# A change to a kernel

A Trainium2 kernel in Tile. Each change is traced through the code before it is run; then its result is given, and at the end why.

## The inputs

From the reference program:

~~~python
kernel_name = 'mk_conv_attn_hybrid_d2_conv_nchw128_340f67'
~~~

The reference program's inputs, by name, type and shape:

~~~text
x: float32 [8, 128, 64, 64]
L0_conv_W_in: float32 [128, 512]
L0_conv_conv_w: float32 [256, 2]
L0_conv_conv_b: float32 [256]
L0_conv_W_x: float32 [256, 40]
L0_conv_W_dt: float32 [8, 256]
L0_conv_b_dt: float32 [256]
L0_conv_A_log: float32 [256, 16]
L0_conv_D: float32 [256]
L0_conv_W_out: float32 [256, 128]
L0_conv_gn_gamma: float32 [128]
L0_conv_gn_beta: float32 [128]
L1_attn_W1: float32 [256, 16]
L1_attn_b1: float32 [16]
L1_attn_w2: float32 [16, 1]
L1_attn_b2: float32 [1]
L1_ffn_gate_w: float32 [64, 128]
L1_ffn_gate_b: float32 [64]
L1_ffn_weight1: float32 [64, 129, 512]
L1_ffn_weight2: float32 [64, 513, 128]
~~~

## The kernel

This version passes the check below. Parts that the changes do not touch are left out, as marked.

~~~python
from contextlib import ExitStack
import concourse.bass as bass
import concourse.tile as tile
from concourse import mybir
from concourse.bass import ds, ts
from concourse.masks import make_identity
from concourse._compat import with_exitstack
F32 = mybir.dt.float32
AF = mybir.ActivationFunctionType
ALU = mybir.AluOpType
AX = mybir.AxisListType
P = 128
CH = 512
NS = 16
# ... lines 15 to 52 left out
):
    nc = tc.nc
    B = x.shape[0]
    L = x.shape[2] * x.shape[3]
    NCH = L // CH
# ... lines 58 to 106 left out
    for at, lo, hi in ((0, DTR, DTR + NS), (32, DTR + NS, DTR + 2 * NS), (64, 0, DTR), (96, 0, DTR)):
        nc.sync.dma_start(wx[:, :, at : at + hi - lo], W_x[:, lo:hi].rearrange("(h p) m -> p h m", p=P))
# ... lines 109 to 131 left out
    with (
        tc.tile_pool(name="prep", bufs=1) as prep,
        tc.tile_pool(name="prep_psum", bufs=1, space=bass.MemoryType.PSUM) as pp,
    ):
# ... lines 136 to 166 left out
        for base, (lo, hi) in zip((0, 64, 96), GROUPS):
            for k in range(hi - lo):
                bits = spread[:, lo + k, base : base + (1 << (hi - lo))].rearrange("p (h t l) -> p h t l", t=2, l=1 << k)
# ... lines 170 to 202 left out
    def mamba(mw, small, psum):
# ... lines 204 to 324 left out
        def sums(c, h):
# ... lines 326 to 340 left out
        def store(c):
# ... lines 342 to 347 left out
            ch[c] = {key: v for key, v in ch[c].items() if key[0] == "hs"} | {"o": o}
# ... lines 349 to 433 left out
        for p in range(NC + NCH + 7):
# ... lines 435 to 438 left out
            def on(c, step, *args):
                if c is not None:
# ... lines 441 to 463 left out
            on(c4, sums, 0)
            on(c3, scan, 2)
            on(c3, outputs, 2)
            on(c4, sums, 1)
            on(c3, others)
            on(c3, vanish)
            on(c2, rounded)
            on(c8, tokens)
            on(c4, gated)
            on(c7, turn)
            on(c1, silu_x)
            on(c1, gate)
            if p < NC + 3:
                on(c5, normal)
            elif p == NC + 3:
                for c in range(NC - NCH, NC):
                    normal(c)
            on(c1, silu_z)
            if p <= NC + 3:
                nc.scalar.preload_act_table_set(LOG_EXP)
            on(c7, taken)
            on(c8, turn_back)
            on(c9, vectors)
            on(c4, back)
            on(c2, inputs)
            on(c4, store)
    def attend(aw, small, ap):
        tiles = []
        for b in range(B):
            for ic in range(NCH):
                d = NQ * ic
                row = [[(jb, 0, CH, 0)] for jb in range(d + 1)]
                row.insert(0 if ic % 2 else d + 1, [(d + 2, 2 * P, 2 * P, 2 * P)])
                row.append([(d + 1, P, 3 * P, P), (d + 3, 3 * P, P, 0)])
                tiles += [(b, ic, pieces) for pieces in row]
        per = len(tiles) // B
        U, V, tok, tt, lnf = {}, {}, {}, {}, {}
        den, num, av, mix, sums, m = {}, {}, {}, {}, {}, {}
        def off(i):
            return min(at for _, _, _, at in tiles[i][2])
        def rounds(cur, nxt):
            parts = [(i, which) for i, which in ((nxt, 0), (cur, 1)) if i is not None]
            for i, which in parts:
                s = "DN"[which]
                (den, num)[which][i] = (
                    ap.tile([P, 2, CH], F32, tag=f"{s}12", name=f"{s}12_{i}"),
                    ap.tile([P, CH], F32, tag=f"{s}0", name=f"{s}0_{i}"),
                )
            for g, ab, rows, k in ((1, 1, 0, 32), (2, 1, 64, 32), (0, 0, 0, 64)):
                for i, which in parts:
                    b, ic, pieces = tiles[i]
                    r = slice(rows + k * which, rows + k * (which + 1))
                    t12, t0 = (den, num)[which][i]
                    for jb, q, n, at in pieces:
                        nc.tensor.matmul(
                            t12[:, g - 1, at : at + n] if g else t0[:, at : at + n],
                            lhsT=V[b, jb // NQ][r, ab, ts(jb % NQ, P)],
                            rhs=U[b, ic][r, ab, q : q + n],
                            start=True,
                            stop=True,
                        )
        def room(k):
            mix[k] = aw.tile([P, 4, CH], F32, tag="mix", bufs=4, name=f"mix{k + 2}")
        def inverses(k, nxt, last):
            x = mix[k]
            if nxt is not None:
                lo = off(nxt)
                d12, d0 = den.pop(nxt)
                nc.scalar.activation(x[:, 1:3, lo:], d12[:, :, lo:], AF.Ln)
                nc.scalar.activation(x[:, 0, lo:], d0[:, lo:], AF.Ln)
            if nxt is not None and last is not None and off(nxt) == off(last):
                nc.scalar.activation(x[:, :, lo:], x[:, :, lo:], AF.Exp, scale=-1.0)
            else:
                if nxt is not None:
                    nc.scalar.activation(x[:, :3, lo:], x[:, :3, lo:], AF.Exp, scale=-1.0)
                if last is not None:
                    lo = off(last)
                    nc.scalar.activation(x[:, 3, lo:], x[:, 3, lo:], AF.Exp, scale=-1.0)
        def ratios(k):
            lo = off(k)
# ... lines 544 to 550 stand in the diff
                if jb >= NQ * ic:
                    e = mix[k + 1][:, 3, ds(at, P)]
# ... lines 553 to 560 stand in the diff
            if first:
                av[0] = ap.tile([P, CH], F32, tag="av", name=f"av{k}")
            for jb, q, n, at in pieces:
                nc.tensor.matmul(
                    av[0][:, q : q + n],
                    lhsT=tok[b, jb // NQ][:, jb % NQ, :],
                    rhs=mix[k + 1][:, 3, at : at + n],
# ... lines 568 to 577 stand in the diff
            st = small.tile([P, NQ, 6], F32, tag="st", name=f"st{n}")
            mv = small.tile([P, NQ, 2], F32, tag="lmv", name=f"lmv{n}")
            rs = small.tile([P, NQ], F32, tag="rs", name=f"rs{n}")
            for q in range(NQ):
                nc.vector.bn_stats(st[:, q, :], src[:, q, :])
            yield "v"
            for q in range(NQ):
                nc.vector.bn_aggr(mv[:, q, :], st[:, q, :])
            nc.vector.tensor_scalar(rs, mv[:, :, 1], EPS, None, ALU.add)
            yield "v"
            nc.scalar.activation(rs, rs, AF.Ln)
            nc.scalar.activation(rs, rs, AF.Exp, scale=-0.5)
            yield "v"
            for q in range(NQ):
                nc.vector.tensor_scalar(
                    dst[:, q, :], src[:, q, :], mv[:, q, 0:1], rs[:, q : q + 1], ALU.subtract, ALU.mult
                )
        def transposed(n, src, dst):
            yield "p"
            pb = bank(f"pb{n}")
            for q in range(NQ):
                nc.tensor.transpose(pb[:, ts(q, P)], src[:, q, :], ident)
            yield "v"
            nc.vector.tensor_copy(dst, pb)
        def bring(b, g):
            n = f"{b}_{g}"
            c = b * NCH + g
            u = U[b, g] = aw.tile([P, 2, CH], F32, tag="U", bufs=4, name=f"U{n}")
            v = V[b, g] = aw.tile([P, 2, CH], F32, tag="V", bufs=NCH + 1, name=f"V{n}")
            queues = (nc.scalar, nc.gpsimd) if c == 0 else (nc.sync, nc.sync)
            for ab, to, at, k in ((1, 0, 64, 32), (1, 64, 96, 32), (0, 0, 0, 64)):
                for which in range(2):
                    rows = slice(to + k * which, to + k * (which + 1))
                    queues[0].dma_start(u[rows, ab, :], uv_dram[c][0, at : at + k, :])
                    queues[1].dma_start(v[rows, ab, :], uv_dram[c][1 + which, at : at + k, :])
            t = tt[b, g] = aw.tile([P, NQ, P], F32, tag="tt", bufs=6, name=f"tt{n}")
            k = tok[b, g] = aw.tile([P, NQ, P], F32, tag="tok", bufs=NCH + 1, name=f"tok{n}")
            for r, dst in enumerate((t, k)):
                nc.sync.dma_start(dst.rearrange("p q c -> p (q c)"), k_dram[c][r])
        def finish(b, ic):
            n = f"{b}_{ic}"
            t = tt[b, ic]
            yield "v"
            for half in range(2):
                yield "p"
                pt = bank(f"pav{n}_{half}")[:, : 2 * (P + 1)].rearrange("p (q c) -> p q c", c=P + 1)
                for q in range(2):
                    nc.tensor.matmul(
                        pt[:, q, :], lhsT=sums[b, ic][:, ts(2 * half + q, P)], rhs=back, start=True, stop=True
                    )
                yield "v"
                rd = small.tile([P, 2], F32, tag="rd", name=f"rd{n}_{half}")
                nc.vector.tensor_scalar(rd, pt[:, :, P], tiny, None, ALU.add)
                nc.vector.reciprocal(rd, rd)
                for q in range(2):
                    k = 2 * half + q
                    nc.vector.scalar_tensor_tensor(
                        t[:, k, :], pt[:, q, :P], rd[:, q : q + 1], t[:, k, :], ALU.mult, ALU.add
                    )
            nc.sync.dma_start(t_dram[b][:, ts(ic, CH)], t.rearrange("p q c -> p (q c)"))
            sums.pop((b, ic))
            routing.append(route(b, ic))
            if ic == NCH - 1:
                routing.append(choose(b))
        def route(b, g):
            n = f"{b}_{g}"
            yield "v"
            if g == 0:
                m[b] = (
                    aw.tile([NE, L], F32, tag="m", name=f"m{b}"),
                    small.tile([NE, NCH, TOPK], F32, tag="cand", name=f"cand{b}"),
                )
            f = lnf[b, g] = aw.tile([P, NQ, P], F32, tag="lnf", bufs=NCH + 1, name=f"lnf{n}")
            yield from normalise(f"f{n}", tt.pop((b, g)), f)
            x = aw.tile([P, CH], F32, tag="xT", bufs=2, name=f"xf{n}")
            yield from transposed(f"f{n}", f, x)
            yield "p"
            pl = bank(f"pl{n}")
            nc.tensor.matmul(pl[:NE, :], lhsT=gwT, rhs=x, start=True, stop=True)
            yield "v"
# ... lines 658 to 660 left out
        def choose(b):
# ... lines 662 to 678 left out
            for h in range(NCH // 2):
                part = w[:, ts(h, 2 * CH)]
                nc.scalar.activation(part, part, AF.Exp, bias=mx[:, 0:1], accum_out=z[:, h : h + 1])
                for g in (2 * h, 2 * h + 1):
                    yield "v"
                    part = w[:, ts(g, CH)]
                    rest = aw.tile([NE, CH], F32, tag="rest", bufs=2, name=f"rest{n}_{g}")
# ... lines 686 to 695 left out
            if b == B - 1:
                mts = []
                for g, tag in enumerate(("D0", "N0", "av", "ms")):
# ... lines 699 to 702 left out
                    mT = aw.tile([P, 8, NE], F32, tag="mT", bufs=2, name=f"mT{n}_{g}")
                    (nc.scalar.copy if g % 2 else nc.vector.tensor_copy)(mT, pm)
                    mts.append(mT)
# ... lines 706 to 710 left out
            for g in range(NCH // 2):
# ... lines 712 to 716 left out
                mT = aw.tile([P, 8, NE], F32, tag="mT", bufs=2, name=f"mT{n}_{g}")
# ... lines 718 to 745 left out
        def halves(tag, bufs, name):
            return [aw.tile([P, 2, CH], F32, tag=tag, bufs=bufs, name=f"{name}_{i}") for i in range(2)]
        def fetch(g):
            if g % 6 == 5:
                first = [aw.tile([P, CH], F32, tag="tok", bufs=NCH + 1, name=f"wa{g}_{j}") for j in range(4)]
                second = [aw.tile([P, CH], F32, tag="tok", bufs=NCH + 1, name=f"wb{g}_{j}") for j in range(4)]
# ... lines 752 to 754 left out
            else:
                whole = aw.tile([P, 4, CH], F32, tag="mix", bufs=4, name=f"wa{g}")
# ... lines 757 to 763 left out
        def stand(g):
            pick = aw.tile([NE, 4, 32], F32, tag="pick", bufs=4, name=f"pick{g}")
            one = ident[:NE, :NE].rearrange("e (j g) -> e j g", g=NE // 4)[:, :, g]
            nc.gpsimd.tensor_copy(pick, one.unsqueeze(2).to_broadcast([NE, 4, 32]))
            vecs = aw.tile([P, 4, 4, B], F32, tag="vecs", bufs=2, name=f"vecs{g}")
# ... lines 769 to 773 left out
        def hidden(g):
# ... lines 775 to 784 left out
            hid = hids[g] = aw.tile([P, NH, P], F32, tag="hid", bufs=2, name=f"hid{g}")
            nc.scalar.activation(hid.rearrange("m h p -> m p h"), ph.rearrange("m (p h) -> m p h", h=NH), AF.Gelu)
        def turned(g):
# ... lines 788 to 791 left out
            hids[g] = aw.tile([P, NH, P], F32, tag="hidT", bufs=2, name=f"hidT{g}")
            nc.vector.tensor_copy(hids[g].rearrange("p h m -> p (h m)"), pt)
        def outs(g):
            po = ap.tile([P, CH], F32, tag=("av", "ms")[g % 2], name=f"po_e{g}")[:, :P]
# ... lines 796 to 801 left out
                        lhsT=hid[:, h, ts(j, 32)],
                        rhs=second[j][:, ts(h, P)],
                        start=False,
                        stop=h == NH - 1,
                    )
            if g % 4 == 0:
                outs4[0] = aw.tile([P, 4, P], F32, tag="lnf", bufs=NCH + 1, name=f"oall{g}")
            nc.vector.tensor_copy(outs4[0][:, g % 4, :], po)
            if g % 4 == 3:
                for j in range(4):
                    nc.gpsimd.dma_start(
                        oe_dram[:, NE // 4 * j + g - 3 : NE // 4 * j + g + 1, :], outs4[0][32 * j : 32 * j + B, :, :]
                    )
            if g == NE // 4 - 1:
                oe[0] = aw.tile([P, B, P], F32, tag="oe", name="oe")
                for half in range(2):
                    nc.gpsimd.dma_start(oe[0][64 * half : 64 * half + NE], oe_dram.rearrange("b e o -> e b o"))
        def gather(b):
            t, w = [], []
            for h in range(2):
                t.append(aw.tile([P, 4, CH], F32, tag="mix", bufs=4, name=f"tb{b}_{h}"))
                nc.sync.dma_start(t[h].rearrange("p k c -> p (k c)"), t_dram[b][:, ts(h, L // 2)])
                w.append(aw.tile([P, 2, CH], F32, tag="V", bufs=NCH + 1, name=f"mb{b}_{h}"))
                for half in range(2):
                    nc.sync.dma_start(
                        w[h][64 * half : 64 * half + NE].rearrange("e k c -> e (k c)"),
                        m_dram[b][:, ts(2 * half + h, 2 * CH)],
                    )
            return t, w
        def scatter(b, t, w):
            for u in range(2):
                r = [aw.tile([P, 2, CH], F32, tag="U", bufs=4, name=f"rb{b}_{u}_{half}") for half in range(2)]
                for k in range(2):
                    if k:
                        pf = [ap.tile([P, CH], F32, tag=tag, name=f"pf{b}_{u}_{tag}") for tag in ("D0", "N0")]
                    else:
                        pf = [
                            ap.tile([P, 2, CH], F32, tag=tag, name=f"pf{b}_{u}_{tag}")[:, 0, :]
                            for tag in ("D12", "N12")
                        ]
                    for half in range(2):
                        rows = slice(64 * half, 64 * half + NE)
                        nc.tensor.matmul(
                            pf[half], lhsT=oe[0][rows, b, :], rhs=w[u][rows, k, :], start=True, stop=False
                        )
                    for half in range(2):
                        for q in range(NQ):
                            nc.tensor.matmul(
                                pf[half][:, ts(q, P)],
                                lhsT=t[half][:, 2 * u + k, ts(q, P)],
                                rhs=ident,
                                start=False,
                                stop=q == NQ - 1,
                            )
                    nc.scalar.copy(r[0][:, k, :], pf[0])
                    nc.vector.tensor_copy(r[1][:, k, :], pf[1])
                for half in range(2):
                    nc.gpsimd.dma_start(
                        outf[b, :, ts(2 * half + u, 2 * CH)], r[half].rearrange("p k c -> p (k c)")
                    )
        def verdict():
            yield "v"
            most = small.tile([P, 1], F32, tag="most", name="most")
            nc.vector.tensor_reduce(most, faded.rearrange("p c h -> p (c h)"), AX.X, ALU.add)
            yield "p"
            total = bank("fade_total")
            nc.tensor.matmul(total[:1, :1], lhsT=most, rhs=ones[:, 0:1], start=True, stop=True)
            yield "v"
            flag = small.tile([1, 1], F32, tag="flag", name="fade_flag")
            nc.vector.tensor_scalar(flag, total[:1, :1], 0.0, None, ALU.is_equal)
            nc.vector.tensor_copy(flag_i, flag)
        finishing, routing = [], [verdict()]
        waits = {}
        def upcoming(lane):
            while lane:
                if id(lane[0]) not in waits:
                    waits[id(lane[0])] = next(lane[0], None)
                if waits[id(lane[0])] is not None:
                    return waits[id(lane[0])]
                del waits[id(lane[0])]
# ... lines 882 to 892 stand in the diff
        nc.scalar.preload_act_table_set(LOG_EXP)
        for g in range(3):
            bring(0, g)
        lanes = [finishing, routing]
        n = len(tiles)
        weighed = []
        for i in range(-2, n + 3):
            cur = i if 0 <= i < n else None
            nxt = i + 2 if i + 2 < n else None
            last = i - 1 if 0 <= i - 1 < n else None
            if 0 <= i < n:
                b, at = divmod(i, per)
                for more, g in begin.get(at, []):
                    if b + more < B:
                        bring(b + more, g)
            if i == -2:
# ... lines 909 to 929 stand in the diff
        nc.sync.dma_start(wb2, weight2[:, NH * P, :])
        rounds_ = NE // 4
# ... lines 932 to 939 stand in the diff
            if g < rounds_:
                if g + 1 < rounds_:
                    stand(g + 1)
                hidden(g)
            if 0 <= g - 1 < rounds_:
                turned(g - 1)
            if g >= 2:
                outs(g - 2)
                if g + 4 < rounds_:
                    fetch(g + 4)
        for b in range(2):
            ready[b] = gather(b)
        for b in range(B):
            scatter(b, *ready.pop(b))
            if b + 2 < B:
                ready[b + 2] = gather(b + 2)
    with (
        tc.tile_pool(name="mwork", bufs=1) as mw,
        tc.tile_pool(name="msmall", bufs=2) as small,
        tc.tile_pool(name="mpsum", bufs=1, space=bass.MemoryType.PSUM) as psum,
        tc.manual_schedule(),
    ):
        mamba(mw, small, psum)
    flag_i = const.tile([1, 1], mybir.dt.int32, name="fade_flag_i")
    with (
        tc.tile_pool(name="awork", bufs=1) as aw,
        tc.tile_pool(name="asmall", bufs=2) as small,
        tc.tile_pool(name="apsum", bufs=1, space=bass.MemoryType.PSUM) as ap,
        tc.manual_schedule(),
    ):
        attend(aw, small, ap)
    return nc.values_load(flag_i, min_val=0, max_val=1)
@with_exitstack
def general_path(
    ctx: ExitStack,
    tc: tile.TileContext,
    x: bass.AP,
    W_in: bass.AP,
    conv_w: bass.AP,
    conv_b: bass.AP,
    W_x: bass.AP,
    W_dt: bass.AP,
    b_dt: bass.AP,
    A_log: bass.AP,
    D: bass.AP,
    W_out: bass.AP,
    gn_gamma: bass.AP,
    gn_beta: bass.AP,
    W1: bass.AP,
    b1: bass.AP,
    w2: bass.AP,
    b2: bass.AP,
    gate_w: bass.AP,
    gate_b: bass.AP,
    weight1: bass.AP,
    weight2: bass.AP,
    out: bass.AP,
):
    nc = tc.nc
    B = x.shape[0]
    L = x.shape[2] * x.shape[3]
    NCH = L // CH
    NB = L // P
    xf = x.rearrange("b c h w -> b c (h w)")
    outf = out.rearrange("b c h w -> b c (h w)")
    ctx.enter_context(nc.allow_non_contiguous_dma(reason="small parameter vectors"))
    const = ctx.enter_context(tc.tile_pool(name="const", bufs=1))
    psum = ctx.enter_context(tc.tile_pool(name="psum", bufs=1, space=bass.MemoryType.PSUM))
    dram = ctx.enter_context(tc.tile_pool(name="dram", bufs=1, space=bass.MemoryType.DRAM))
    def ps_big(name):
        return psum.tile([P, 2, CH], F32, tag="big", bufs=2, name=name)
    def ps_one(name):
        return psum.tile([P, CH], F32, tag="one", bufs=4, name=name)
    ident = const.tile([P, P], F32, name="ident")
    make_identity(nc, ident)
    ones = const.tile([P, P], F32, name="ones")
    nc.gpsimd.memset(ones, 1.0)
    later = const.tile([P, P], F32, name="later")
    nc.gpsimd.affine_select(
        out=later, in_=ones, pattern=[[1, P]], compare_op=ALU.is_gt, fill=0.0, base=0, channel_multiplier=-1
# ... lines 1020 to 1087 left out
    with tc.tile_pool(name="work", bufs=1) as work, tc.tile_pool(name="small", bufs=2) as small:
        def pair(tag, name, bufs=2):
# ... lines 1090 to 1243 left out
        def attention(b, t, tok, xT):
# ... lines 1245 to 1261 left out
            IC = 2 * CH
            for ic in range(L // IC):
                pav = [ps_one(f"pav{b}_{ic}_{i}") for i in range(2)]
                pdn = [ps_one(f"pdn{b}_{ic}_{i}") for i in range(2)]
                njb = (ic + 1) * (IC // P)
                def weights(jb, psc):
                    off = max(0, jb * P - ic * IC)
                    e = work.tile([P, IC], F32, tag="hs", name=f"e{b}_{ic}_{jb}", bufs=2)
                    psf = psc.rearrange("p i c -> p (i c)")
                    nc.scalar.activation(e[:, off:], psf[:, off:], AF.Exp, bias=b2r)
                    if jb * P >= ic * IC:
                        nc.vector.tensor_tensor(e[:, ds(off, P)], e[:, ds(off, P)], later, ALU.mult)
                    for i in range(2):
                        lo = max(off, i * CH)
                        if lo >= (i + 1) * CH:
                            continue
                        last = jb == ic * (IC // P) + (i + 1) * (CH // P) - 1
                        for acc, lhsT in ((pav[i], tok[:, jb, :]), (pdn[i], ones)):
                            nc.tensor.matmul(
                                acc[:, lo - i * CH :], lhsT=lhsT, rhs=e[:, lo : (i + 1) * CH], start=jb == 0, stop=last
                            )
                pending = None
                for jb in range(njb):
                    off = max(0, jb * P - ic * IC)
                    psc = ps_big(f"psc{b}_{ic}_{jb}")
                    for n in range(16):
                        s, q = divmod(n, 4)
                        th = work.tile([P, IC], F32, tag=("da", "db")[n % 2], name=f"th{b}_{ic}_{jb}_{n}", bufs=2)
                        col = jb * 16 + 4 * q + s
                        nc.scalar.activation(
                            th[:, off:], f[:, ic * IC + off : (ic + 1) * IC], AF.Tanh, bias=gb[:, col : col + 1]
                        )
                        for i in range(2):
                            lo = max(off, i * CH)
                            if lo < (i + 1) * CH:
                                nc.tensor.matmul(
                                    psc[ts(q, 32), i, lo - i * CH :],
                                    lhsT=w2z[:, s, :],
                                    rhs=th[:, lo : (i + 1) * CH],
# ... lines 1301 to 1303 left out
                        if n == 3 and pending is not None:
# ... lines 1305 to 1307 left out
                for i in range(2):
                    r = work.tile([P, CH], F32, tag="hc", name=f"r{b}_{ic}_{i}", bufs=2)
# ... lines 1310 to 1312 left out
                    cols = ds(ic * IC + i * CH, CH)
# ... lines 1314 to 1364 left out
    with tc.tile_pool(name="moe", bufs=1) as moe:
# ... lines 1366 to 1376 left out
        for g in range(NE // EG):
            w1t, w2t = [], []
            for i in range(EG // EL):
# ... lines 1380 to 1387 left out
                w1t.append(wa)
                w2t.append(wb)
# ... lines 1390 to 1428 left out
def attention_groups(nc, pool):
    same = pool.tile([NS, NS], F32, name="same")
    nc.gpsimd.memset(same, 1.0)
    for lo, hi in GROUPS[1:]:
        right = same[:, lo:]
        nc.gpsimd.affine_select(
            out=right, in_=right, pattern=[[0, NS - lo]], compare_op=ALU.is_ge, fill=0.0, base=-lo, channel_multiplier=1
        )
        left = same[:, :lo]
        nc.gpsimd.affine_select(
            out=left, in_=left, pattern=[[0, lo]], compare_op=ALU.is_ge, fill=0.0, base=lo - 1, channel_multiplier=-1
# ... lines 1440 to 1443 left out
def fractions_hold(tc, W1, b1, w2, b2):
    nc = tc.nc
    with (
        tc.tile_pool(name="guard", bufs=1) as pool,
        tc.tile_pool(name="guard_psum", bufs=1, space=bass.MemoryType.PSUM) as psum,
    ):
        same, size = attention_groups(nc, pool)
# ... lines 1451 to 1467 left out
        sums = psum.tile([NS, 1], F32, name="bsum")
        nc.tensor.matmul(sums, lhsT=same, rhs=b, start=True, stop=True)
        nc.vector.tensor_copy(bound[:, 2:3], sums)
# ... lines 1471 to 1473 left out
        for i, (lo, hi) in enumerate(GROUPS):
            nc.vector.tensor_reduce(top[:, i : i + 1], rows[:, lo:hi], AX.X, ALU.max)
# ... lines 1476 to 1492 left out
        for i, (lo, hi) in enumerate(GROUPS):
            nc.vector.tensor_scalar(
                worst[:, i : i + 1], total[:, i : i + 1], FRACTION_MAX - 0.6931472 * (hi - lo), None, ALU.is_le
# ... lines 1496 to 1529 left out
def kernel(**inputs):
# ... lines 1531 to 1537 left out
    for name in _INS:
        a = _np.ascontiguousarray(inputs[name])
        arrays[f"in_{name}_dram"] = a
        args.append(nc.dram_tensor(f"in_{name}_dram", a.shape, _mybir.dt.from_np(a.dtype), kind="ExternalInput").ap())
    shape = tuple(inputs["x"].shape)
    args.append(nc.dram_tensor("out_0_dram", shape, _mybir.dt.float32, kind="ExternalOutput").ap())
# ... lines 1544 to 1547 left out
~~~

## The check

Each version is built for the chip and then run in the instruction-level simulator with its race detector on. The run must end, and the outputs must be finite and agree with the reference within bounds. A version can fail by a data race, a semaphore race, a deadlock, NaN or inf, wrong values, a read of memory that it has not written, or a refusal by the build. The simulator fills memory that was never written with NaN and refuses most reads of bytes that still belong to an earlier tile. Tile gives a tile its slot at its first write; tiles of one tag take their slots in the order in which the code first writes them, while other ready work may be reordered; a deadlock over slots is found when the kernel is built.

## Change 1, to the kernel above

~~~diff
--- before.py
+++ after.py
@@ -544,7 +544,6 @@
             r, (n12, n0) = mix[k - 2], num.pop(k)
             nc.vector.tensor_tensor(r[:, 1:3, lo:], r[:, 1:3, lo:], n12[:, :, lo:], ALU.mult)
             nc.vector.tensor_tensor(r[:, 0, lo:], r[:, 0, lo:], n0[:, lo:], ALU.mult)
-            nc.gpsimd.tensor_tensor(mix[k + 1][:, 3, lo:], r[:, 1, lo:], r[:, 2, lo:], ALU.add)
         def causal(k):
             _, ic, pieces = tiles[k]
             for jb, _, _, at in pieces:
@@ -553,8 +552,9 @@
                     nc.vector.tensor_tensor(e, e, later, ALU.mult)
         def scores(k):
             lo = off(k)
-            s = mix[k + 1][:, 3, lo:]
-            nc.vector.tensor_tensor(s, s, mix[k - 2][:, 0, lo:], ALU.add)
+            r = mix[k - 2]
+            nc.vector.tensor_tensor(r[:, 1, lo:], r[:, 1, lo:], r[:, 2, lo:], ALU.add)
+            nc.gpsimd.tensor_tensor(mix[k + 1][:, 3, lo:], r[:, 0, lo:], r[:, 1, lo:], ALU.add)
         def weigh(k):
             b, ic, pieces = tiles[k]
             first, last = pieces[0][0] == 0, len(pieces) == 2
@@ -568,10 +568,11 @@
                     start=first,
                     stop=last and jb == pieces[-1][0],
                 )
-            if last:
-                sums[b, ic] = aw.tile([P, CH], F32, tag="sums", name=f"sums{k}")
-                nc.vector.tensor_copy(sums[b, ic], av[0])
-                finishing.append(finish(b, ic))
+            return (b, ic) if last else None
+        def take(b, ic):
+            sums[b, ic] = aw.tile([P, CH], F32, tag="sums", bufs=2, name=f"sums{b}_{ic}")
+            nc.vector.tensor_copy(sums[b, ic], av[0])
+            finishing.append(finish(b, ic))
         def bank(name):
             return ap.tile([P, CH], F32, tag="ms", name=name)
         def normalise(n, src, dst):
@@ -882,11 +883,9 @@
                 done.append(lane.pop(0))
             return None
         done = []
-        def advance(kind, most):
-            for lane in lanes:
-                if most and upcoming(lane) == kind:
-                    waits[id(lane[0])] = next(lane[0], None)
-                    most -= 1
+        def advance(some):
+            for lane in some:
+                waits[id(lane[0])] = next(lane[0], None)
         def busy():
             return any(upcoming(lane) is not None for lane in lanes)
         begin = {124: [(1, 0)], 128: [(1, 1)], 132: [(1, 2)], 10: [(0, 3)], 24: [(0, 4)], 44: [(0, 5)], 66: [(0, 6)], 92: [(0, 7)]}
@@ -909,21 +908,28 @@
                 room(-2)
             if i < n:
                 room(i + 1)
-            advance("v", 3)
+            kinds = [(lane, upcoming(lane)) for lane in lanes]
             rounds(cur, nxt)
             if nxt is not None or last is not None:
                 inverses(i, nxt, last)
-            if i >= 2 and i - 2 < n:
+            order = []
+            if i >= 3 and i - 3 not in weighed:
+                order = [i - 3] if off(i - 3) == 0 or tiles[i - 4][:2] == tiles[i - 3][:2] else [i - 2, i - 3]
+                weighed = order
+            at_once = i - 2 in order
+            if at_once:
                 causal(i - 2)
             if cur is not None:
                 ratios(cur)
+            complete = [k for k in map(weigh, order) if k is not None]
+            advance([lane for lane, kind in kinds if kind == "p"][:1])
+            if i >= 2 and i - 2 < n and not at_once:
+                causal(i - 2)
+            advance([lane for lane, kind in kinds if kind == "v"])
+            if cur is not None:
                 scores(cur)
-            if i >= 3 and i - 3 not in weighed:
-                order = [i - 3] if off(i - 3) == 0 or tiles[i - 4][:2] == tiles[i - 3][:2] else [i - 2, i - 3]
-                for k in order:
-                    weigh(k)
-                weighed = order
-            advance("p", 1)
+            for key in complete:
+                take(*key)
         wb1 = aw.tile([NE, NH * P], F32, tag="wb1", name="wb1")
         nc.sync.dma_start(wb1, weight1[:, P, :])
         wb2 = aw.tile([NE, P], F32, tag="wb2", name="wb2")
@@ -932,8 +938,8 @@
         for g in range(6):
             fetch(g)
         while busy():
-            advance("v", 3)
-            advance("p", 1)
+            for kind in "vp":
+                advance([lane for lane in lanes if upcoming(lane) == kind])
         hids, outs4, oe, ready, stands = {}, [None], {}, {}, {}
         stand(0)
         for g in range(rounds_ + 2):
~~~

### Trace

1. The diff, in order.
 - `ratios`: loses the GpSimd add into `mix[k + 1][:, 3]`.
 - `scores`: VectorE adds `r[:, 2]` into `r[:, 1]`; GpSimd then writes `mix[k + 1][:, 3]` from `r[:, 0]` and `r[:, 1]`.
 - `weigh`: returns `(b, ic)` on the last tile of a row. `take` holds the copy out of `av`; tag `sums` goes to `bufs=2`.
 - `advance`: takes a list of lanes instead of a kind and a count.
 - Main loop: kinds are read once at the top; weigh moves before scores; the "p" step runs before the "v" steps; causal is early or late by `at_once`; take comes last.
 - Drain loop: every lane of a kind advances, "v" then "p".

2. `scores`: who writes its inputs? `mix[k-2]` slices 1:3 and 0 receive Ln and Exp in `inverses(k-2, nxt=k)` from `off(k)` on, and `ratios(k)` multiplies them with num. The printed `scores` runs after `ratios` in the same trip and uses the same `lo`. All operands are SBUF tiles from `aw`, so the PSUM bar does not touch this GpSimd add (the Trainium skill bars GpSimd from PSUM). The VectorE inputs share start partition 0. The sum is (r1+r2)+r0 as before, up to order. Tile tracks the write of `r[:, 1]` before the GpSimd read, which closes this place.

3. Is slice 3 of `mix[k+1]` written before it is read? At i=0, `room(1)` runs, then `scores(0)` writes `mix[1][:,3]`. At i=1, `inverses(1, 3, 0)` exponentiates it. At i=n-1, `scores(n-1)` writes `mix[n]`, whose room came from `room(i + 1)`; at i=n, `inverses(n, None, n-1)` reads it. First writes of the tag go -2, -1, 0 (all by `inverses`), then 1 by `scores(0)`, and so on: in order.

 Four slots: `mix[i+1]` replaces `mix[i-3]`. Its last users are `scores(i-1)`, reading `mix[i-3]`, and `weigh(i-4)`, at trip i-1 at the latest. Both precede it in code.

4. Causal against weigh. Ordinary trip: `weigh(i-3)` needs `causal(i-3)`, which ran late in trip i-1. Paired trip, row ic=1: d=4, tiles 3..9, tile 3 has offset 256. At i=6, `off(3)` is not 0 and tile 2 is in another row, so order=[4, 3]; `i-2`=4 is in it, and `causal(4)` runs first. At i=7, `i-3`=4 is in `weighed`, so order is empty, and `causal(5)` runs late. `weighed` keeps [4, 3], as before. `mix[5][:,3]` for tile 4 was exponentiated at trip 5. Each tile gets causal once, before its weighing.

5. Can `av[0]` be replaced before `take`? A paired order holds tiles of one row: the off tile and the jb=0 tile, neither with two pieces. So a completing order is a single last tile, and `take` comes in the same trip. The next `first` is in a later trip. For row 0, tile 2 is weighed at i=5 and taken at i=5; the next av starts at i=6. The old copy orders before the new first write.

6. `sums` slots. `finish` advances v, p, v, p, v, one per trip. Taken at 5, it uses trips 6 to 10; the matmuls reading `sums` fall at 7 and 9. Row lengths are 4·ic+3, that is 3, 7, ..., 31, total 136. The shortest distance is a batch change: row 7 taken at T, row 0 at T+3, row 1 at T+10. Row 7's last read is at T+4, so two slots suffice in code order. Growth is 2 KiB per partition; with const and parts of `choose` left out, the total cannot be formed.

7. The lane calls. Does a stale kind advance the wrong generator? The kinds come from `upcoming`, which leaves a live generator at `lane[0]`. The "p" advance touches one lane, the "v" advance others. `finish` appending a route adds only at the tail. A lane empty at the top has kind None and is skipped. `take` appends after both advances. No StopIteration escapes, since `next` has a default. Closed.

8. The `ms` bank has one buffer, and "p" now precedes "v". Does a new bank get written before the previous one's read in code?
 `finish(0,0)` ends at 10. `route(0,0)` then does v at 11, 12, 13, 14, p at 15, v at 16. `finish(0,1)`, taken at 12 (tile 9), does v 13, p 14, v 15, p 16, v 17. At trip 15 the transposes into `pb` are issued before VectorE reads `pav` half 0, and at trip 16 `pav` half 1 is issued before `tensor_copy(dst, pb)`. So the inversion does occur.
 Is there a cycle? TensorE's transpose waits for release of the older bank; the releasing reads are VectorE instructions of the same trip. Ahead of them on VectorE stand `ratios(cur)` (needs `rounds`, issued earlier on TensorE) and `causal` (needs ACT from an earlier trip). The reads need only the older matmul. `take` needs `weigh`, issued before the "p" step. None needs the blocked TensorE instruction. Tags keep first-write order while other ready work may go on, so the wait ends. What remains is whether `manual_schedule` holds one total order; the printed lines do not say.

9. The drain loop lets both lanes do "p" in one pass: finishing's bank, then routing's. In the next "v" pass finishing reads first, then routing. Same shape as step 8, no cycle. `choose(B-1)`, which takes D0, N0, av and ms, follows `finish(B-1, 7)`, taken at the last trip, so finishing is empty by then.

10. Slower routing: a lane now makes one step per trip, where a "v" and a "p" could share one. `tt` has 6 slots: (b+1, 6), brought at 66, reuses (b+1, 0), whose route waits behind `choose(b)`. `choose(b)` begins near 16 of the batch, leaving about 50 trips. Its steps are partly left out; the printed loop has eight "v" steps. No overrun can be shown.

11. Weighing. Data flow, indices and slots hold on the printed lines. The riskiest new access is the first write of an `ms` bank at trip 15 ahead of the older bank's read; it closes because the reads in `advance([lane for lane, kind in kinds if kind == "v"])` depend on no later TensorE work. Should it fail, a slot deadlock at the build is likeliest, then space for the second `sums`. The version is expected to pass.

Verdict before the run: it passes the check (chance of passing: 66 in 100).

### Result

The version passed the check. It also gave the right result on a Trainium2 chip.

## Why change 1 passed

A near version deadlocked:

~~~text
DeadlockException: Deadlock detected!
Tile sums1_0_14216 (needed by I-14217, InstTensorCopy from kernel.py::574) is waiting for a slot of tag 'sums' of pool 'awork' (bufs=1); all of that tag's slots are held by sums0_7_14142.
Tile av140_14234 (needed by I-14235, InstMatmult from kernel.py::564) is waiting for a slot of tag 'av' of pool 'apsum' (bufs=1); all of that tag's slots are held by av136_14160.
If the tiles on a line above must be live at the same time, raise bufs= for their tag or give some of them another tag.
  line 1550, in kernel: with _tile.TileContext(nc) as tc:
~~~

From that version to this one:

~~~diff
--- before.py
+++ after.py
@@ -571,5 +571,5 @@
             return (b, ic) if last else None
         def take(b, ic):
-            sums[b, ic] = aw.tile([P, CH], F32, tag="sums", name=f"sums{b}_{ic}")
+            sums[b, ic] = aw.tile([P, CH], F32, tag="sums", bufs=2, name=f"sums{b}_{ic}")
             nc.vector.tensor_copy(sums[b, ic], av[0])
             finishing.append(finish(b, ic))
~~~

The tightest place is the batch change, and `bufs=2` on tag `sums` keeps it right. In this version a lane advances one step per trip, since `kinds` is read once at the top. The rows of a batch hold 3, 7, ..., 31 tiles, 136 in all.

`sums0_7` is taken at trip 138. `finish(0, 7)` then steps at 139 (v), 140 (p), 141 (v), 142 (p), so its last read of `sums0_7` is at 142. Row 0 of batch 1 ends with tile 138 and is taken at 141, one trip before that read.

With one slot, the copy into `sums1_0` waits for `sums0_7`. That copy is also what frees `av136`. At 142 `weigh(140)` opens `av140` and stands in the code before the "p" step, so the matmuls that would release `sums0_7` are behind it on TensorE. That closes the cycle. The message names both slot waits; the TensorE link is read from the code.

With two slots the copy proceeds. The next `sums` tile, for row 1, comes at 148, after 142.

The earlier passing kernel could keep one slot: `advance("v", 3)` at the top and `advance("p", 1)` at the end shared a trip, so both reads were done by 140, before 141.

The trace in hindsight. Step 6 decided it: it put the last read of `sums` at T+4 and the next take at T+3, and found two slots enough. Step 11, however, named the `ms` bank as the riskiest access, while the near version's failure lies at `sums` and `av`; step 6 did not show that one slot would close a cycle through `av140`.

The pass settles the doubts in step 8 about `manual_schedule`, in step 6 about the space total, and in step 10 about slower routing, for the shapes checked. Steps 6, 8 and 10 rested partly on left-out lines or on the builder's unseen behaviour. The chip run settles the result there separately.

To carry over. When a change makes a generator advance one step per trip instead of two, recount the trip of its last read of each single-slot tile against the trip of the next first write, at the shortest distance between them (here the batch change). Then see which later instruction on the reading engine could stand in front of that read.
